# Edge counts narrowed to uint16 in SBUF before the indirect accumulate that builds the adjacency

A Trainium2 kernel in raw Bass, reviewed for correctness before it was run.

## The reference

~~~python
import numpy as np
import jax
import jax.numpy as jnp
def _softmax(x, axis=-1):
    return jax.nn.softmax(x, axis=axis)
def _gelu(x):
    return jax.nn.gelu(x, approximate=True)
def _silu(x):
    return jax.nn.silu(x)
def _sigmoid(x):
    return jax.nn.sigmoid(x)
def _layernorm(x, axis=-1, eps=1e-05):
    m = jnp.mean(x, axis=axis, keepdims=True)
    v = jnp.var(x, axis=axis, keepdims=True)
    return (x - m) / jnp.sqrt(v + eps)
def _scatter_add(tgt, idx, src, axis=0):
    return tgt.at[idx].add(src)
def _segment_sum(src, seg, n):
    return jax.ops.segment_sum(src, seg, n)
kernel_name = 'mk_gnn_ffn_d2_gnn_r16_c1856a'
def setup_inputs(seed: int=0):
    np.random.seed(seed)
    _w = jnp.asarray
    def _rec_inputs():
        import jax
        import jax.numpy as jnp
        _gk = jax.random.key(seed)
        x = -6.415e-05 + 1 * jax.random.normal(jax.random.fold_in(_gk, 1), (625, 1024), jnp.float32)
        _s = jax.random.randint(jax.random.fold_in(_gk, 2), (10000,), 0, 625, jnp.int32)
        _d = jax.random.randint(jax.random.fold_in(_gk, 3), (10000,), 0, 625, jnp.int32)
        _loop = jnp.arange(625, dtype=jnp.int32)
        src = jnp.concatenate([_s, _d, _loop])
        dst = jnp.concatenate([_d, _s, _loop])
        _o = jnp.argsort(dst, stable=True)
        src = src[_o]
        dst = dst[_o]
        edge_type_8 = jax.random.randint(jax.random.fold_in(_gk, 12), (20625,), 0, 8, jnp.int32)
        return (x, src, dst, edge_type_8)
    x, src, dst, edge_type_8 = _rec_inputs()
    def _L0_gnn_setup():
        import jax, jax.numpy as jnp
        import numpy as np
        N, D, R, E = (625, 1024, 8, 5000)
        def _rgcn(x, edge_index, edge_type, weight, root, bias):
            src, dst = (edge_index[0], edge_index[1])
            msgs = x[src]
            out = x @ root + bias
            n = x.shape[0]
            for r in range(weight.shape[0]):
                mask = (edge_type == r).astype(x.dtype)
                sums = jax.ops.segment_sum(msgs * mask[:, None], dst, num_segments=n)
                cnt = jax.ops.segment_sum(mask, dst, num_segments=n)
                mean = sums / jnp.maximum(cnt, 1.0)[:, None]
                out = out + mean @ weight[r]
            return out
        key = jax.random.key(seed)
        ks = jax.random.split(key, 8)
        s = 1.0 / np.sqrt(D)
        x = jax.random.normal(ks[0], (N, D), dtype=jnp.float32)
        edge_index = jax.random.randint(ks[1], (2, E), 0, N, dtype=jnp.int64)
        edge_type = jax.random.randint(ks[2], (E,), 0, R, dtype=jnp.int64)
        weight = jax.random.normal(ks[3], (R, D, D), dtype=jnp.float32) * s
        root = jax.random.normal(ks[4], (D, D), dtype=jnp.float32) * s
        bias = jnp.zeros((D,), dtype=jnp.float32)
        w_gate = jax.random.normal(ks[5], (2 * D, D), dtype=jnp.float32) * (1.0 / np.sqrt(2 * D))
        b_gate = jnp.zeros((D,), dtype=jnp.float32)
        return {'x': x, 'edge_index': edge_index, 'edge_type': edge_type, 'weight': weight, 'root': root, 'bias': bias, 'w_gate': w_gate, 'b_gate': b_gate}
    _L0_gnn_all = _L0_gnn_setup()
    _L0_gnn_in = {k: v for k, v in _L0_gnn_all.items() if k in ('weight', 'root', 'bias', 'w_gate', 'b_gate')}
    del _L0_gnn_all
    def _L0_ffn_setup():
        import jax, jax.numpy as jnp
        import numpy as np
        EPS = 1e-05
        key = jax.random.key(seed)
        kx, kw, kb = jax.random.split(key, 3)
        B, S, K, N = (8, 512, 1024, 1024)
        x = jax.random.normal(kx, (B, S, K), dtype=jnp.float32)
        W = jax.random.normal(kw, (N, K), dtype=jnp.float32) * 0.02
        weight_scale = jnp.maximum(jnp.max(jnp.abs(W), axis=1, keepdims=True) / 127.0, EPS)
        weight_int8 = jnp.clip(jnp.round(W / weight_scale), -128, 127).astype(jnp.int8)
        bias = jax.random.normal(kb, (N,), dtype=jnp.float32) * 0.01
        return {'x': x, 'weight_int8': weight_int8, 'weight_scale': weight_scale, 'bias': bias}
    _L0_ffn_all = _L0_ffn_setup()
    _L0_ffn_in = {k: v for k, v in _L0_ffn_all.items() if k in ('weight_int8', 'weight_scale', 'bias')}
    del _L0_ffn_all
    def _L1_gnn_setup():
        import jax, jax.numpy as jnp
        import numpy as np
        N = 1250
        E = 20000
        D_IN = 1024
        D_OUT = 1024
        key = jax.random.key(seed)
        k1, k2, k3, k4 = jax.random.split(key, 4)
        x = jax.random.normal(k1, (N, D_IN), dtype=jnp.float32)
        edge_index = jax.random.randint(k2, (2, E), 0, N, dtype=jnp.int64)
        W = jax.random.normal(k3, (D_OUT, D_IN), dtype=jnp.float32) * (1.0 / np.sqrt(D_IN))
        b = jax.random.normal(k4, (D_OUT,), dtype=jnp.float32) * 0.01
        return {'x': x, 'edge_index': edge_index, 'W': W, 'b': b}
    _L1_gnn_all = _L1_gnn_setup()
    _L1_gnn_in = {k: v for k, v in _L1_gnn_all.items() if k in ('W', 'b')}
    del _L1_gnn_all
    def _L1_ffn_setup():
        import math
        import jax, jax.numpy as jnp
        import numpy as np
        H = 1024
        F = 256
        E = 8
        TOP_K = 2
        CAP_FACTOR = 1.25
        MIN_CAP = 4
        SHARED_SCALE = 0.1
        def _top2_gating(logits, capacity):
            N, nE = logits.shape
            gates = jax.nn.softmax(logits, axis=-1)
            idx1 = jnp.argmax(gates, axis=-1)
            mask1 = jax.nn.one_hot(idx1, nE, dtype=gates.dtype)
            idx2 = jnp.argmax(gates * (1.0 - mask1), axis=-1)
            mask2 = jax.nn.one_hot(idx2, nE, dtype=gates.dtype)
            pos1 = jnp.cumsum(mask1, axis=0) - mask1
            mask1 = mask1 * (pos1 < capacity)
            pos2 = jnp.cumsum(mask2, axis=0) - mask2 + jnp.sum(mask1, axis=0, keepdims=True)
            mask2 = mask2 * (pos2 < capacity)
            g1 = jnp.sum(gates * mask1, axis=-1)
            g2 = jnp.sum(gates * mask2, axis=-1)
            denom = jnp.maximum(g1 + g2, jnp.finfo(gates.dtype).eps)
            g1, g2 = (g1 / denom, g2 / denom)
            loc1 = jnp.sum(pos1 * mask1, axis=-1).astype(jnp.int32)
            loc2 = jnp.sum(pos2 * mask2, axis=-1).astype(jnp.int32)
            oh1 = jax.nn.one_hot(loc1, capacity, dtype=gates.dtype)
            oh2 = jax.nn.one_hot(loc2, capacity, dtype=gates.dtype)
            combine = (g1[:, None] * mask1)[:, :, None] * oh1[:, None, :] + (g2[:, None] * mask2)[:, :, None] * oh2[:, None, :]
            dispatch = (combine > 0).astype(gates.dtype)
            return (combine, dispatch)
        key = jax.random.key(seed)
        ks = jax.random.split(key, 10)
        s_h = 1.0 / math.sqrt(H)
        s_f = 1.0 / math.sqrt(F)
        return {'hidden_states': jax.random.normal(ks[0], (2, 128, H), jnp.float32), 'router_w': jax.random.uniform(ks[1], (H, E), jnp.float32, -s_h, s_h), 'w1': jax.random.uniform(ks[2], (E, H, F), jnp.float32, -s_h, s_h), 'b1': jax.random.uniform(ks[3], (E, F), jnp.float32, -s_h, s_h), 'w2': jax.random.uniform(ks[4], (E, F, H), jnp.float32, -s_f, s_f), 'b2': jax.random.uniform(ks[5], (E, H), jnp.float32, -s_f, s_f), 'sw1': jax.random.uniform(ks[6], (H, F), jnp.float32, -s_h, s_h), 'sb1': jax.random.uniform(ks[7], (F,), jnp.float32, -s_h, s_h), 'sw2': jax.random.uniform(ks[8], (F, H), jnp.float32, -s_f, s_f), 'sb2': jax.random.uniform(ks[9], (H,), jnp.float32, -s_f, s_f)}
    _L1_ffn_all = _L1_ffn_setup()
    _L1_ffn_in = {k: v for k, v in _L1_ffn_all.items() if k in ('router_w', 'w1', 'b1', 'w2', 'b2', 'sw1', 'sb1', 'sw2', 'sb2')}
    del _L1_ffn_all
    return {'x': x, 'src': src, 'dst': dst, 'edge_type_8': edge_type_8, 'L0_gnn_weight': _L0_gnn_in['weight'], 'L0_gnn_root': _L0_gnn_in['root'], 'L0_gnn_bias': _L0_gnn_in['bias'], 'L0_gnn_w_gate': _L0_gnn_in['w_gate'], 'L0_gnn_b_gate': _L0_gnn_in['b_gate'], 'L0_ffn_weight_int8': _L0_ffn_in['weight_int8'], 'L0_ffn_weight_scale': _L0_ffn_in['weight_scale'], 'L0_ffn_bias': _L0_ffn_in['bias'], 'L1_gnn_W': _L1_gnn_in['W'], 'L1_gnn_b': _L1_gnn_in['b'], 'L1_ffn_router_w': _L1_ffn_in['router_w'], 'L1_ffn_w1': _L1_ffn_in['w1'], 'L1_ffn_b1': _L1_ffn_in['b1'], 'L1_ffn_w2': _L1_ffn_in['w2'], 'L1_ffn_b2': _L1_ffn_in['b2'], 'L1_ffn_sw1': _L1_ffn_in['sw1'], 'L1_ffn_sb1': _L1_ffn_in['sb1'], 'L1_ffn_sw2': _L1_ffn_in['sw2'], 'L1_ffn_sb2': _L1_ffn_in['sb2']}
def reference(x, src, dst, edge_type_8, L0_gnn_weight, L0_gnn_root, L0_gnn_bias, L0_gnn_w_gate, L0_gnn_b_gate, L0_ffn_weight_int8, L0_ffn_weight_scale, L0_ffn_bias, L1_gnn_W, L1_gnn_b, L1_ffn_router_w, L1_ffn_w1, L1_ffn_b1, L1_ffn_w2, L1_ffn_b2, L1_ffn_sw1, L1_ffn_sb1, L1_ffn_sw2, L1_ffn_sb2):
    import jax
    import jax.numpy as jnp
    def _L0_gnn_ref(x, edge_index, edge_type, weight, root, bias, w_gate, b_gate):
        import jax, jax.numpy as jnp
        import numpy as np
        N, D, R, E = (625, 1024, 8, 5000)
        def _rgcn(x, edge_index, edge_type, weight, root, bias):
            src, dst = (edge_index[0], edge_index[1])
            msgs = x[src]
            out = x @ root + bias
            n = x.shape[0]
            for r in range(weight.shape[0]):
                mask = (edge_type == r).astype(x.dtype)
                sums = jax.ops.segment_sum(msgs * mask[:, None], dst, num_segments=n)
                cnt = jax.ops.segment_sum(mask, dst, num_segments=n)
                mean = sums / jnp.maximum(cnt, 1.0)[:, None]
                out = out + mean @ weight[r]
            return out
        u = _rgcn(x, edge_index, edge_type, weight, root, bias)
        z = jnp.concatenate([u, x], axis=1) @ w_gate + b_gate
        h = jnp.tanh(u) * z + x * (1.0 - z)
        return h
    def _L0_ffn_ref(x, weight_int8, weight_scale, bias):
        import jax, jax.numpy as jnp
        import numpy as np
        EPS = 1e-05
        B, S, K = x.shape
        x2 = x.reshape(-1, K)
        x_scale = jnp.maximum(jnp.abs(x2).max() / 127.0, EPS)
        x_int8 = jnp.clip(jnp.round(x2 / x_scale), -128, 127).astype(jnp.int8)
        acc_i32 = jax.lax.dot_general(x_int8, weight_int8.T, dimension_numbers=(((1,), (0,)), ((), ())), preferred_element_type=jnp.int32)
        out = acc_i32.astype(jnp.float32) * x_scale * weight_scale.T
        out = out + bias
        return out.reshape(B, S, -1)
    def _L1_gnn_ref(x, edge_index, W, b):
        import jax, jax.numpy as jnp
        import numpy as np
        N = 1250
        E = 20000
        D_IN = 1024
        D_OUT = 1024
        num_nodes = x.shape[0]
        self_idx = jnp.arange(num_nodes, dtype=edge_index.dtype)
        ei = jnp.concatenate([edge_index, jnp.stack([self_idx, self_idx], axis=0)], axis=1)
        row, col = (ei[0], ei[1])
        h = jnp.einsum('nd,od->no', x, W) + b
        deg = jnp.zeros((num_nodes,), dtype=h.dtype).at[row].add(1.0)
        deg_inv_sqrt = deg ** (-0.5)
        norm = deg_inv_sqrt[row] * deg_inv_sqrt[col]
        msg = norm[:, None] * h[col]
        out = jax.ops.segment_sum(msg, row, num_segments=num_nodes)
        return out
    def _L1_ffn_ref(hidden_states, router_w, w1, b1, w2, b2, sw1, sb1, sw2, sb2):
        import math
        import jax, jax.numpy as jnp
        import numpy as np
        H = 1024
        F = 256
        E = 8
        TOP_K = 2
        CAP_FACTOR = 1.25
        MIN_CAP = 4
        SHARED_SCALE = 0.1
        def _top2_gating(logits, capacity):
            N, nE = logits.shape
            gates = jax.nn.softmax(logits, axis=-1)
            idx1 = jnp.argmax(gates, axis=-1)
            mask1 = jax.nn.one_hot(idx1, nE, dtype=gates.dtype)
            idx2 = jnp.argmax(gates * (1.0 - mask1), axis=-1)
            mask2 = jax.nn.one_hot(idx2, nE, dtype=gates.dtype)
            pos1 = jnp.cumsum(mask1, axis=0) - mask1
            mask1 = mask1 * (pos1 < capacity)
            pos2 = jnp.cumsum(mask2, axis=0) - mask2 + jnp.sum(mask1, axis=0, keepdims=True)
            mask2 = mask2 * (pos2 < capacity)
            g1 = jnp.sum(gates * mask1, axis=-1)
            g2 = jnp.sum(gates * mask2, axis=-1)
            denom = jnp.maximum(g1 + g2, jnp.finfo(gates.dtype).eps)
            g1, g2 = (g1 / denom, g2 / denom)
            loc1 = jnp.sum(pos1 * mask1, axis=-1).astype(jnp.int32)
            loc2 = jnp.sum(pos2 * mask2, axis=-1).astype(jnp.int32)
            oh1 = jax.nn.one_hot(loc1, capacity, dtype=gates.dtype)
            oh2 = jax.nn.one_hot(loc2, capacity, dtype=gates.dtype)
            combine = (g1[:, None] * mask1)[:, :, None] * oh1[:, None, :] + (g2[:, None] * mask2)[:, :, None] * oh2[:, None, :]
            dispatch = (combine > 0).astype(gates.dtype)
            return (combine, dispatch)
        B, S, h = hidden_states.shape
        x = hidden_states.reshape(-1, h)
        N = x.shape[0]
        capacity = min(max(MIN_CAP, math.ceil(TOP_K * CAP_FACTOR * N / E)), N)
        logits = x @ router_w
        combine, dispatch = _top2_gating(logits, capacity)
        expert_in = jnp.einsum('nec,nh->ech', dispatch, x)
        hmid = jax.nn.silu(jnp.einsum('ech,ehf->ecf', expert_in, w1) + b1[:, None, :])
        expert_out = jnp.einsum('ecf,efh->ech', hmid, w2) + b2[:, None, :]
        y = jnp.einsum('nec,ech->nh', combine, expert_out)
        shared = jax.nn.silu(x @ sw1 + sb1) @ sw2 + sb2
        out = y + SHARED_SCALE * shared
        return out.reshape(B, S, h)
    edge_index = jnp.stack([src, dst])
    x = x + _L0_gnn_ref(_layernorm(x, axis=-1), edge_index, edge_type_8, L0_gnn_weight, L0_gnn_root, L0_gnn_bias, L0_gnn_w_gate, L0_gnn_b_gate)
    x = x + _L0_ffn_ref(_layernorm(x, axis=-1)[None], L0_ffn_weight_int8, L0_ffn_weight_scale, L0_ffn_bias)[0]
    x = x + _L1_gnn_ref(_layernorm(x, axis=-1), edge_index, L1_gnn_W, L1_gnn_b)
    x = x + _L1_ffn_ref(_layernorm(x, axis=-1)[None], L1_ffn_router_w, L1_ffn_w1, L1_ffn_b1, L1_ffn_w2, L1_ffn_b2, L1_ffn_sw1, L1_ffn_sb1, L1_ffn_sw2, L1_ffn_sb2)[0]
    return x
_drawn_inputs = setup_inputs
def setup_inputs(seed=0):
    import zlib
    import numpy as np
    out = dict(_drawn_inputs(seed))
    spreads = {'L0_gnn_bias': (0.0, 0.1), 'L0_gnn_b_gate': (0.0, 0.1)}
    factors = {'L0_ffn_bias': 8.0,
     'L1_gnn_b': 8.0,
     'L1_ffn_b1': 45.286,
     'L1_ffn_b2': 6.239,
     'L1_ffn_sw1': 8.0,
     'L1_ffn_sb1': 30.413,
     'L1_ffn_sw2': 8.0,
     'L1_ffn_sb2': 51.225}
    for name, (base, spread) in spreads.items():
        noise = np.random.default_rng([zlib.crc32(name.encode()), seed]).standard_normal(out[name].shape)
        drawn = base * np.exp(spread * noise) if base else spread * noise
        out[name] = jnp.asarray(drawn.astype(out[name].dtype))
    for name, factor in factors.items():
        out[name] = (out[name] * factor).astype(out[name].dtype)
    return out
~~~

## The kernel before

This version passed the check below.

Parts that the change does not touch are left out, as marked.

~~~python
from contextlib import ExitStack
import numpy as np
import concourse.bass as bass
from concourse import mybir
F32 = mybir.dt.float32
F32R = mybir.dt.float32r
BF16 = mybir.dt.bfloat16
I32 = mybir.dt.int32
U16 = mybir.dt.uint16
I8 = mybir.dt.int8
ALU = mybir.AluOpType
ACT = mybir.ActivationFunctionType
AX = mybir.AxisListType.X
N, D, R, E = 625, 1024, 8, 20625
P, C = 125, 5
NPAD = 626
HV = ((0, 314), (314, 312))
HX = D + 2
TH = HX // 3
RI = R * N
TILES = 164
TG = 4
HR = 112
NG = TILES // TG
DUMMY = N * RI
ACCN = 128 * 24544
EARLIER = 1024.0
CAP = 196
HC = CAP // 2
NS = 8 * CAP
NSP = NS + 2 * C * 128
NS7 = 7 * CAP
EPS = 1e-5
MAGIC = 12582912.0
RT = 10
SW = 2048
NHE = 8
NB = 8
WINDOWS = {(0, 1): (0, 2, 4, 6), (1, 0): (0, 1, 2, 4, 5, 6), (1, 1): (0, 2, 4), (2, 0): (2, 4, 6), (2, 1): (0, 2, 4, 6),
           (8, 0): (), (8, 1): ()}
SOLE = 5
ROWS = [[(slice(0, 128), c * P, 128)] for c in range(C - 1)] + [[(slice(0, 112), 500, 112), (slice(112, P), 612, 13)]]
HALF = (slice(0, 512), slice(512, D))
LV = ((0, 250), (250, 124), (374, 252))
LATE = [(R - 2, 0), (R - 1, 0), (R - 2, 1), (R - 2, 2), (R - 1, 1), (R - 1, 2)]
ORDER = [(r, q) for r in range(R - 2) for q in range(3)] + LATE
UNITS = [*range(1, R + 1), 0]
FAST = (4, 5, 6, 7, 8)
KINDS = ("b11", "t2", "t3", "t1", "t4", "b21", "b22")
FL = 4 * len(KINDS)
KEYS_IN_FAST = {u: (3, 10, 17, 24) for u in FAST}
S_IN = ((1, 1), (2, 0))
# ... lines 53 to 96 left out
def gnn_ffn_kernel(nc, x, src, dst, typ, w_root, w_rel, w_gate, w_gnn, w_e1, w_e2, w_s1, w_s2, w_int8,
                   rbias, gbias, wscale, fbias, nbias, router, b1, b2, out):
    hd = nc.dram_tensor("h_scratch", (R, 128, C * HX), F32, kind="Internal").ap()
    xed = nc.dram_tensor("xe_scratch", (NSP, D), F32, kind="Internal").ap()
    eod = nc.dram_tensor("eo_scratch", (NS7 + 128, D), F32, kind="Internal").ap()
    atld = nc.dram_tensor("at_scratch", (C, P, N), F32, kind="Internal").ap()
    keyd = nc.dram_tensor("key_scratch", (2 * HR, 128), F32, kind="Internal").ap()
    accd = [nc.dram_tensor(f"adj_scratch{i}", (ACCN, 1), U16, kind="Internal").ap() for i in range(2)]
    keyflat = keyd.rearrange("t q -> (t q)")
    with ExitStack() as ctx:
        def sb(name, shape, dt, where=ctx):
            return where.enter_context(nc.sbuf_tensor(name, shape, dt))
# ... lines 109 to 111 left out
        xqT = sb("xqT", [128, 8, N], BF16, phx)
        phx.close()
        gh = sb("gh", [P, C, D], F32R, phx)
        gl = sb("gl", [P, C, D], F32R, phx)
        phx.close()
        S7 = sb("S7", [HC, 2, N], F32R, phx)
        phx.close()
        hsm, hsh, hsl = (sb(n, [128, 2, NPAD], t, phx) for n, t in (("hsm", F32), ("hsh", F32R), ("hsl", F32R)))
        hm, hh, hl = (sb(n, [128, 2, 2, CAP], t, phx) for n, t in (("hm", F32), ("hh", F32R), ("hl", F32R)))
        SI = sb("SI", [128, 2, C], I32, phx)
# ... lines 122 to 130 left out
        MK = sb("MK", [P, 2, C, 8], F32, phx)
# ... lines 132 to 134 left out
        comb = sb("comb", [P, C, 9], F32, phx)
        phx.close()
        xTh = sb("xTh", [128, 8, NPAD], F32R)
        xTl = sb("xTl", [128, 8, NPAD], F32R)
# ... lines 139 to 141 left out
        Sx = sb("Sx", [128, 10, 4, P], F32R, phx)
        phx.close()
        U128 = sb("U", [128, C, D], F32)
        stage = sb("stage", [128, 2, SW], F32)
        rh = sb("rh", [128, RT, 512], F32R)
        rl = sb("rl", [128, RT, 512], F32R)
        EOs = sb("EOs", [HC, 3, D], F32, phx)
        phx.close()
        stageC = sb("stageC", [128, SW], F32, phx)
        V2 = sb("V2", [128, 2, 512], F32, phx)
        phx.close()
        AT128 = sb("AT", [128, C, N], F32R)
        stageE = sb("stageE", [128, SW], F32, phx)
        phx.close()
        BA128 = sb("BA", [128, D], F32)
        BB128 = sb("BB", [128, D], F32)
        ident = sb("ident", [128, 128], F32)
        identb = sb("identb", [128, 128], BF16)
        onesf = sb("onesf", [128, 128], F32)
        st = sb("st", [P, C, 2, 6], F32)
        mv = sb("mv", [P, C, 2], F32)
        sm = sb("sm", [P, 8, C], F32)
        epst = sb("epst", [P, 1], F32)
        magt = sb("magt", [P, 1], F32)
        deg = sb("deg", [P, 4, C], F32)
        many = sb("many", [1, 1], I32)
        qs = sb("qs", [P, 8], F32)
        ex = sb("ex", [P, 4], F32)
        triu = sb("triu", [128, 128], F32)
        wt8 = sb("wt8", [P, 8], F32)
        dms = sb("dms", [128, 2 * C], F32)
        dms7 = sb("dms7", [128, 1], F32)
        rw = sb("rw", [128, 8, 8], F32)
        rwh = sb("rwh", [128, 8, 8], F32R)
        rwl = sb("rwl", [128, 8, 8], F32R)
        b1s = sb("b1s", [128, 9, 2], F32)
        V3 = sb("V3", [128, 2, 512], F32, phx)
        phx.close()
        W8a = sb("W8a", [128, 4, D // 4], I32)
        ps = ctx.enter_context(nc.psum_tensor("ps", [128, NB, 512], F32))
        ph1 = ExitStack()
        Atot128 = sb("Atot", [128, C, N], F32, ph1)
        sb("hole1", [128, NHE * 514 - C * N], F32, ph1)
        acb1 = sb("acb1", [128, C * N], F32, ph1)
        He2 = sb("He2", [P, 2, 512], F32, ph1)
        crow = sb("crow", [1, N], F32, ph1)
        sb("hole2", [P, 9851 - NHE * 514 - C * N - 1024 - N], F32, ph1)
        Ar128 = sb("Ar", [128, 2, C, N], F32R, ph1)
        ph1.close()
        ph0 = ExitStack()
        He = sb("He", [128, NHE, 514], F32, ph0)
        V5 = sb("V5", [128, 512], F32, phx)
        phx.close()
        er = [sb(f"er{i}", [128, 2, 128], I32, ph0) for i in range(3)]
        kr0 = sb("kr0", [HR, 2, 128], F32, ph0)
        kr1 = sb("kr1", [HR, 2, 128], F32, ph0)
        kc = sb("kc", [128, TILES], F32, ph0)
        KR = sb("KR", [128, 4, TG * 128], F32, ph0)
        EQ = sb("EQ", [128, TG, TG * 128], BF16, ph0)
        later = sb("later", [128, (2 * TG - 1) * 128], BF16, ph0)
        cnt = sb("cnt", [128, TILES], F32, ph0)
        kd1 = sb("kd1", [128, TILES], F32, ph0)
        idx = sb("idx", [128, TILES], I32, ph0)
        dum = sb("dum", [128, TG], F32, ph0)
        Z = sb("Z", [128, 1534], F32, ph0)
        Sy = sb("Sy", [128, 6, 4, P], F32R, ph0)
        stageD = sb("stageD", [128, SW], F32, ph0)
        ph0.close()
        ph3 = ExitStack()
        uTh = sb("uTh", [128, 8, NPAD], F32R, ph3)
        uTl = sb("uTl", [128, 8, NPAD], F32R, ph3)
        sb("hole3", [P, 2 * C * D - 16 * NPAD], F32, ph3)
        X128 = sb("X", [128, C, D], F32, ph3)
        ph3.close()
        U, AT, BA, BB, Atot, Ar, X = (t[0:P] for t in (U128, AT128, BA128, BB128, Atot128, Ar128, X128))
        ph4 = ExitStack()
        sb("hole4", [128, 3 * C * D], F32, ph4)
        W8b = sb("W8b", [128, 4, D // 4], I32, ph4)
        ph4.close()
        ph5 = ExitStack()
        xeh = sb("xeh", [128, 2, 8, CAP], F32R, ph5)
        xel = sb("xel", [128, 2, 8, CAP], F32R, ph5)
        ph5.close()
        G = sb("G", [128, 2 * C, D], F32, ph5)
        ph5.close()
        lgT = BA[0:8, 0:N]
        row_most = sm[:].rearrange("p a c -> p (a c)")[:, 4 * C:5 * C + 1]
        cn = st[:].rearrange("p c a b -> p (c a b)")[:, 0:R * C].rearrange("p (r c) -> p r c", r=R)
        value_of, counts, known = {}, [], []
        def if_many(e, name, over, rare):
            if known:
                e.br_cmp(e.value_load(many[0:1, 0:1]), 0, f"no_large_counts_{name}", f"large_counts_{name}", "IS_EQ").branch_hint(over)
                with nc.body(f"large_counts_{name}", valid_engines=[e.engine]):
                    rare()
                    e.br(f"no_large_counts_{name}")
                nc.switch_bb(f"no_large_counts_{name}")
            else:
                rare()
        def count(name, step=1):
            counts.append(Count(ctx.enter_context(nc.semaphore(name)), value_of, step))
            return counts[-1]
        def at(*event):
            return value_of[event] if known else value_of.get(event, (None, 0))
        product = count("products_done")
        a_hi, v_lo = count("act_high_parts"), count("dve_low_parts")
        a_row, v_row, p_row = count("act_done"), count("dve_done"), count("pool_done")
        a_out, v_out = count("act_evicted"), count("dve_evicted")
        f_pe, f_dve = count("many_products"), count("many_dve")
        g_pe, g_dve = count("rest_products"), count("rest_dve")
        d_group = [count(f"weights{i}", 16) for i in range(5)]
        d_x = [count(f"x_in{c}", 16) for c in range(C)]
        d_edge, d_key = count("edges_in", 16), count("keys_out", 16)
        d_ba, d_bb = count("row_a_in", 16), count("row_b_in", 16)
        d_zero, d_slot = [count(f"adj_zeroed{i}", 16) for i in range(2)], count("slots_zeroed", 16)
        d_kr = [count(f"key_rows{i}", 16) for i in range(4)]
        d_kr_first = [count(f"first_key_rows{i}", 16) for i in range(4)]
        d_acc = [count(f"adj_added{i}", 16) for i in range(2)]
        d_both = [count(f"adj_both{i}", 16) for i in range(2)]
        d_he = [count(f"h_out{i}", 16) for i in range(NHE)]
        d_adj = [count(f"adj_in{i}", 16) for i in range(2)]
        d_adj_first = [count(f"adj_first{i}", 16) for i in range(2)]
        d_xc = [count(f"x_again{c}", 16) for c in range(C)]
        d_fb = [count(f"x_plus_fbias{c}", 16) for c in range(C)]
        d_fa, d_fh, d_ft, d_gr = (count(f"{n}", 16) for n in ("many_adj", "many_h", "many_rest", "rest_in"))
        d_sm, d_b2, d_w8 = count("router_in", 16), count("b2_in", 16), count("int8_in", 16)
        d_sc = count("slots_filled", 16)
        d_xe = [count(f"slots_in{i}", 16) for i in range(4)]
        d_eo = [count(f"expert_out{i}", 16) for i in range(3)]
        d_g = [count(f"expert_back{i}", 16) for i in range(2 * C)]
        d_out, d_pad = count("out_stored", 16), count("u_rows_in", 16)
        banks = Banks()
        groups, tiles, tile, vacant, latest = [], [], {}, [], {}
# ... lines 274 to 346 left out
        def step(i):
            return range(i, i + C) if i in in_h else range(i, i + 1)
        def high_parts(e, on, to, split):
            i = split[0]
            while i < len(tiles) and step(i)[-1] < to:
                s, h, _ = places(i)
                on.wait_ge(*at(*tiles[i][0]))
# ... lines 354 to 358 left out
            split[0] = i
        def low_parts(e, on, to, split):
            i = split[0]
            while i < len(tiles) and step(i)[-1] < to:
                s, h, l = places(i)
                on.wait_ge(*at("hi", i))
                e.tensor_tensor(l, s, h.bitcast(F32), ALU.subtract).then_inc(*v_lo.up(*[("lo", t) for t in step(i)]))
                i = step(i)[-1] + 1
            split[0] = i
        adj_zeros = [[t.rearrange("(p a b) o -> p a (b o)", p=128, a=8)[:, a, :] for a in range(8)] for t in accd]
        adder = lambda g: g % 2 if g >= SOLE else 0
        zeros = []
        xev = xed[0:NS, :].rearrange("r d -> (r d)").rearrange("(p q) -> p q", p=128)
        for a in range(0, NS * D // 128, 1534):
            n = min(1534, NS * D // 128 - a)
            zeros.append((xev[:, a:a + n], Z[:, 0:n]))
        zeros.append((eod[NS7:NS7 + 128, :], Z[:, 0:D]))
# ... lines 376 to 386 left out
        sums = [slice(0, 4 * P), slice(4 * P, N)]
        adjacency = lambda r, i: bass.AP(accd[i].tensor, r * N, [[RI, 128], [P * RI, C], [1, N]])
        acb = [a.bitcast(U16)[:, 0:C * N] for a in (AT128[:].rearrange("p c i -> p (c i)"), acb1[:])]
        acr = [a.rearrange("p (c i) -> p c i", c=C) for a in acb]
        counts_in = acb1[:].rearrange("p (c i) -> p c i", c=C)
        flat = Atot128[:].rearrange("p c i -> p (c i)")
        ar_flat = lambda b: Ar128[:, b, :, :].rearrange("p c i -> p (c i)")
        PARTS = [(slice(2, TH), slice(0, TH - 2)), (slice(0, TH), slice(TH - 2, 2 * TH - 2)), (slice(0, TH), slice(2 * TH - 2, D))]
# ... lines 395 to 399 left out
        def sync(e, on):
            def load(g):
# ... lines 402 to 407 left out
                if name[0] == "h":
                    for c in range(C):
                        on.wait_ge(*at("h_out", name[1], min(name[2], 1), c))
                if name in (("e1", 2, 0), ("e2", 0, 0, 0)):
                    on.wait_ge(*at("slots_in", 0, 1))
                to = place[where][:, 0:n * width]
                if name[0] == "h":
                    to = to.rearrange("p (k n) -> p k n", k=n)
                e.dma_start(to, source).then_inc(*d_group[where].up(("loaded", g)))
            first = lambda *name: tiles[tile[name]][0][1]
            def rows_in(to, c, sem, *events):
                for place, row, n in ROWS[c]:
                    e.dma_start(to[place, c, :], x[row:row + n, :]).then_inc(*sem.up(*events))
            rows_in(U128, 0, d_x[0], ("x", 0))
            rows_in(U128, 1, d_x[1], ("x", 1))
# ... lines 423 to 435 left out
            for g in range(2, first("h", 0, 0, 0)):
# ... lines 437 to 454 left out
                if 6 <= g < 8:
                    on.wait_ge(*at("Z"))
                    for a in range(4 * (g - 6), 4 * (g - 5)):
                        e.dma_start(adj_zeros[1][a], Z[:].bitcast(U16)).then_inc(*d_zero[1].up(("adj zero", 1)))
                if 16 <= g < 16 + len(zeros):
                    on.wait_ge(*at("Z"))
# ... lines 461 to 504 left out
        def tensor(e, on):
# ... lines 506 to 557 left out
            def keys_turned(c):
                if c == 1:
                    b, freed = banks.take(("keys",), ("key columns",))
                    for g in range(2):
                        on.wait_ge(*at("key rows"))
                        for ev in freed:
                            on.wait_ge(*at(*ev))
                        rows = (HR, TILES - HR)[g]
                        e.transpose(ps[:, b, g * HR:g * HR + rows], kr1[0:rows, g, :], ident[0:rows, 0:rows]).then_inc(*product.up(("keys turned",)))
                    banks.drop(("keys",))
# ... lines 568 to 979 left out
        def scalar(e, on):
            split = [0]
            def h_store(u, c, hf):
                n = out_no[u, c, hf]
                on.wait_ge(*at("he", u, c, hf))
                if hf == 0:
                    to, rows = h_of(u - 1)[:, c, 0:514], He[:, n % NHE, :]
                else:
                    to, rows = h_of(u - 1)[:, c, 514:HX], He[:, n % NHE, 2:514]
                e.dma_start(to, rows).then_inc(*d_he[n % NHE].up(("he slot", n), ("h_out", u - 1, hf, c)))
            def h_copy(u, c, hf, b, *ready):
                n = out_no[u, c, hf]
# ... lines 992 to 996 left out
            def fast_between(i):
                for u in FAST:
# ... lines 999 to 1022 left out
                    if i - F0[u] == 39:
                        for c in (0, 2, 4):
                            h_store(u, c, 1)
            def highs(to):
                while split[0] < to and split[0] < len(tiles):
                    i = split[0]
                    fast_between(i)
                    high_parts(e, on, step(i)[-1] + 1 if step(i)[-1] < to else i, split)
                    if split[0] == i:
                        break
# ... lines 1033 to 1191 left out
            def logits(v):
                v0, vn = LV[v]
                vv = min(vn, N - v0)
                on.wait_ge(*at("logits", v))
                on.wait_ge(*at("g low", C - 1, 1))
# ... lines 1197 to 1271 left out
        def vector(e, on):
            split = [0]
            def summed(u, kind, h, a, b, to, *ready):
                for ev in ready:
                    on.wait_ge(*at(*ev))
                cols = slice(1024 * h, 1024 * h + 1024)
                e.tensor_tensor(place[to][:, cols], place[a][:, cols], place[b][:, cols], ALU.add).then_inc(*v_row.up(("made", u, kind, h)))
            def split_off(u, kind, h):
                return [(part, tile["fast", u, kind, 2 * h + j]) for part in ("hi", "lo") for j in range(2)]
# ... lines 1281 to 1313 left out
            def fast_after(i):
                for u in FAST:
# ... lines 1316 to 1325 left out
                    if i - F0[u] == 7:
                        summed(u, "t3", 1, 1, 2, 1, ("made", u, "t1", 1))
                        summed(u, "t4", 1, 3, 4, 3, ("loaded", of["b21"]), *split_off(u, "t2", 1))
            def lows(to):
                while split[0] < to and split[0] < len(tiles):
                    i = split[0]
                    if step(i)[-1] >= to:
                        break
                    fast_before(i)
# ... lines 1335 to 1378 left out
                s, y, a, f = (sm[:, i, c:c + 1] for i in range(4))
                on.wait_ge(*at(name, "root", c))
                e.reciprocal(y, s).then_inc(*v_row.up((name, "y", c)))
                on.wait_ge(*at(name, "y", c))
                e.scalar_tensor_tensor(out=a, in0=mv[:, c, 1:2], scalar=EPS, in1=y, op0=ALU.add, op1=ALU.mult).then_inc(*v_row.up((name, "a", c)))
                on.wait_ge(*at(name, "a", c))
                e.scalar_tensor_tensor(out=a, in0=a, scalar=-0.5, in1=y, op0=ALU.mult, op1=ALU.mult).then_inc(*v_row.up((name, "b", c)))
                on.wait_ge(*at(name, "b", c))
                e.scalar_tensor_tensor(out=f, in0=a, scalar=1.5, in1=y, op0=ALU.add, op1=ALU.mult).then_inc(*v_row.up((name, "f", c)))
                on.wait_ge(*at(name, "f", c))
                if shift:
                    e.scalar_tensor_tensor(out=a, in0=mv[:, c, 0:1], scalar=-1.0, in1=f, op0=ALU.mult, op1=ALU.mult).then_inc(*v_row.up((name, "shift", c)))
                else:
                    for ev in ready:
                        on.wait_ge(*at(*ev))
                    e.tensor_scalar(U[:, c, :], source[:, c, :], mv[:, c, 0:1], f, ALU.subtract, ALU.mult).then_inc(*v_row.up((name, "norm", c)))
            def turned(name, c, th, tl, quarters=(0, 1)):
                for q in quarters:
                    b = banks.of[name, "turn", c, q]
                    h, l = (t[:, 4 * q:4 * q + 4, c * P:(c + 1) * P] for t in (th, tl))
                    on.wait_ge(*at(name, "hi", c, q))
                    e.tensor_tensor(l, ps[:, b, 0:4 * P].rearrange("p (k n) -> p k n", k=4), h.bitcast(F32), ALU.subtract).then_inc(
                        *v_out.up((name, "lo", c, q)))
            def measured(c):
                stats("n1", c, 0, U, ("x", c))
                stats("n1", c, 1, U)
                begin("n1", c)
            def normed(c):
                finish("n1", c, U, False)
            def key_window(g):
                cols = slice(g * TG, (g + 1) * TG)
                on.wait_ge(*at("kr", g))
                on.wait_ge(*at("key columns"))
                on.wait_ge(*at("later"))
                if g:
                    on.wait_ge(*at("cnt", g - 1))
                for j in range(TG):
                    t, j0 = g * TG + j, (TG - 1 - j) * 128
                    e.scalar_tensor_tensor(out=EQ[:, j, :], in0=KR[:, g % 4, :], scalar=kc[:, t:t + 1], in1=later[:, j0:j0 + TG * 128],
                                           op0=ALU.is_equal, op1=ALU.mult, accum_out=cnt[:, t:t + 1]).then_inc(*v_row.up(("equal", g), ("cnt", g)))
                on.wait_ge(*at("kd"))
                on.wait_ge(*at("cnt", g))
                e.scalar_tensor_tensor(out=kd1[:, cols], in0=cnt[:, cols], scalar=EARLIER, in1=kd1[:, cols], op0=ALU.is_lt, op1=ALU.mult).then_inc(
                    *v_row.up(("kd first", g)))
                on.wait_ge(*at("kd first", g))
                e.tensor_tensor(idx[:, cols], kd1[:, cols], dum[:], ALU.add).then_inc(*v_row.up(("idx", g)))
            e.memset(epst[:], EPS).then_inc(*v_row.up())
            e.memset(magt[:], MAGIC).then_inc(*v_row.up(("eps",)))
            e.memset(U128[96:128, C - 1, :], 0.0).then_inc(*v_row.up(("last rows zero",)))
            measured(0)
            measured(1)
            normed(0)
            normed(1)
            lows(2)
            turned("n1", 0, xTh, xTl)
            lows(4)
            turned("n1", 1, xTh, xTl)
            lows(6)
            on.wait_ge(*at("edges"))
            e.scalar_tensor_tensor(out=kr0[:], in0=er[0][0:HR], scalar=float(RI), in1=er[1][0:HR], op0=ALU.mult, op1=ALU.add).then_inc(
                *v_row.up(("key place",)))
            on.wait_ge(*at("key place"))
            e.scalar_tensor_tensor(out=kr1[:], in0=er[2][0:HR], scalar=float(N), in1=kr0[:], op0=ALU.mult, op1=ALU.add).then_inc(
                *v_row.up(("key sum",)))
            lows(8)
            measured(2)
            normed(2)
            for c in range(2, C):
                if c + 1 < C:
                    measured(c + 1)
                turned("n1", c, xTh, xTl)
                if c + 1 < C:
                    normed(c + 1)
                if c == 3:
                    on.wait_ge(*at("keys turned"))
                    e.tensor_copy(kc[:], ps[:, banks.of["keys",], 0:TILES]).then_inc(*v_out.up(("key columns",)))
                    on.wait_ge(*at("key columns"))
                    on.wait_ge(*at("dum"))
                    e.tensor_tensor(kd1[:].rearrange("p (g t) -> p g t", t=TG), kc[:].rearrange("p (g t) -> p g t", t=TG),
                                    dum[:].unsqueeze(1).broadcast_to([128, NG, TG]), ALU.subtract).then_inc(*v_row.up(("kd",)))
            lows(10)
            on.wait_ge(*at("ident"))
            e.tensor_copy(identb[:], ident[:]).then_inc(*v_row.up(("identb",)))
            on.wait_ge(*at("n1", "f", C - 1))
            e.tensor_tensor(norm1[:, 0, :].unsqueeze(2), mv[:, :, 0:1], sm[:, 3, :].unsqueeze(2), ALU.mult).then_inc(*v_row.up(("first shift",)))
            e.tensor_scalar(norm1[:, 1, :], sm[:, 3, :], -1.0, None, ALU.mult).then_inc(*v_row.up())
            e.tensor_scalar(norm1[:, 2, :], sm[:, 3, :], 1.0, None, ALU.add).then_inc(*v_row.up())
            on.wait_ge(*at("first shift"))
            e.tensor_scalar(norm1[:, 3, :], norm1[:, 0, :], -1.0, None, ALU.mult).then_inc(*v_row.up(("first kept",)))
# ... lines 1468 to 1497 left out
            def spread(r, q, c):
                b, (cols, to) = banks.of["spread", r, q, c], PARTS[q]
                on.wait_ge(*at("spread", r, q, c))
                if q == 0:
# ... lines 1502 to 1505 left out
                for hf in range(2):
                    on.wait_ge(*at(*(("u", r, c, q) if r else ("u", 0, c, hf))))
                e.scalar_tensor_tensor(out=U[:, c, to], in0=ps[0:P, b, cols], scalar=rc[:, r, c:c + 1], in1=U[:, c, to],
                                       op0=ALU.mult, op1=ALU.add).then_inc(*v_out.up(("u", r + 1, c, q)))
            for r, q in ORDER[:-2]:
# ... lines 1511 to 1581 left out
            def extremes(hf):
                on.wait_ge(*at("x1", C - 1, hf))
                e.tensor_reduce(ex[:, hf:hf + 1], X[:, C - 1, HALF[hf]], AX, ALU.max).then_inc(*v_row.up(("extremes", hf)))
                e.tensor_reduce(ex[:, 2 + hf:3 + hf], X[:, C - 1, HALF[hf]], AX, ALU.min).then_inc(*v_row.up(("extremes", hf)))
            for n in range(15):
                lows(Z0 + RT + n + 1)
# ... lines 1588 to 1631 left out
            def rounded(c):
                on.wait_ge(*at("q magic", c))
                on.wait_ge(*at("used", tile["gate", 1, 7]))
                e.tensor_scalar(xq[:, c, :], U[:, c, :], -MAGIC, 127.0, ALU.add, ALU.min).then_inc(*v_row.up(("q", c)))
            def quantised(c):
                pb = ps[:, banks.of["q", c], :].bitcast(BF16)
# ... lines 1638 to 1777 left out
            e.scalar_tensor_tensor(out=ga[6][:], in0=pos[:, 0, :, :], scalar=float(CAP), in1=MK[:, 0, :, :], op0=ALU.is_lt, op1=ALU.mult).then_inc(
                *v_row.up(("kept 1",)))
            e.tensor_scalar(tot[:, 0, 0, :], off[:, 0, C, :], float(CAP), None, ALU.min).then_inc(*v_row.up(("taken",)))
            on.wait_ge(*at("taken"))
            e.tensor_tensor(pos[:, 1, :, :], pos[:, 1, :, :], tot[:, 0, 0, :].unsqueeze(1).broadcast_to([P, C, 8]), ALU.add).then_inc(*v_row.up(("pos 2",)))
# ... lines 1783 to 1801 left out
            on.wait_ge(*at("slot 7 or none"))
            e.tensor_scalar(SI7[:].rearrange("p k c -> p (k c)"), sif[:], dms7[:, 0:1], None, ALU.min).then_inc(*v_row.up(("SI7",)))
            e.tensor_tensor(p7[:].unsqueeze(2), sv[:].rearrange("p k c n -> p (k c) n")[:, :, 7:8], dms[0:P].unsqueeze(2), ALU.add).then_inc(*v_row.up(("p7s",)))
            on.wait_ge(*at("p7s"))
            e.tensor_tensor(p7[:, 0:C], p7[:, 0:C], p7[:, C:2 * C], ALU.min).then_inc(*v_row.up(("p7",)))
            middle(8, 0, (hsm, hsh, hsl), ("gnn end",))
            lows(S1 + RT)
# ... lines 1809 to 1843 left out
            def slots(n):
                for j in range(2):
                    for k4 in range(2):
                        ks, cols = slice(4 * k4, 4 * k4 + 4), slice(j * HC, (j + 1) * HC)
                        on.wait_ge(*at("xeh", n, j, k4))
                        e.tensor_tensor(xel[:, n % 2, ks, cols], ps[:, banks.of["slots", n, j, k4], 0:4 * HC].rearrange("p (k n) -> p k n", k=4),
                                        xeh[:, n % 2, ks, cols].bitcast(F32), ALU.subtract).then_inc(*v_out.up(("xel", n, j, k4)))
            def routed_in(n):
                for t in range(4):
# ... lines 1853 to 1960 left out
            for ev in rest_starts:
                on.wait_ge(*at(*ev))
            for hf in range(2):
                on.wait_ge(*at("g products", hf, C - 1))
                for c in range(C):
                    e.scalar_tensor_tensor(out=X[:, c, HALF[hf]], in0=ps[0:P, banks.of["rest", c], :], scalar=deg[:, 3, c:c + 1], in1=X[:, c, HALF[hf]],
                                           op0=ALU.mult, op1=ALU.add).then_inc(*g_dve.up(("g x", hf)))
            on.wait_ge(*at("g x", 1))
        def pool(e, on):
            loose = dict(allow_small_or_imprecise_dtypes=True)
            e.memset(onesf[:], 1.0).then_inc(*p_row.up(("ones",)))
            for i in range(3):
                e.memset(er[i][:], 0).then_inc(*p_row.up(("er zero", i)))
            on.wait_ge(*at("ones"))
            e.affine_select(out=ident[:], in_=onesf[:], pattern=[[-1, 128]], compare_op=ALU.is_equal, fill=0.0, base=0,
                            channel_multiplier=1).then_inc(*p_row.up(("ident",)))
            e.memset(Z[:], 0.0).then_inc(*p_row.up(("Z",)))
            e.memset(He[:], 0.0).then_inc(*p_row.up(("he zero",)))
            on.wait_ge(*at("he zero"))
            e.memset(He[:, :, 0:1], 1.0).then_inc(*p_row.up(("he edge",)))
            on.wait_ge(*at("n1", "norm", 1))
            e.memset(later[:], 1.0).then_inc(*p_row.up(("later ones",)))
            on.wait_ge(*at("later ones"))
            e.affine_select(out=later[:], in_=later[:], pattern=[[1, (2 * TG - 1) * 128]], compare_op=ALU.is_ge, fill=EARLIER, base=(1 - TG) * 128,
                            channel_multiplier=-1).then_inc(*p_row.up(("later",)))
            e.iota(dum[:], pattern=[[128, TG]], base=DUMMY, channel_multiplier=1, **loose).then_inc(*p_row.up(("dum",)))
            e.affine_select(out=triu[:], in_=onesf[:], pattern=[[1, 128]], compare_op=ALU.is_gt, fill=0.0, base=0,
                            channel_multiplier=-1).then_inc(*p_row.up(("triu",)))
            e.iota(wt8[:], pattern=[[-1, 8]], base=8, channel_multiplier=0, **loose).then_inc(*p_row.up(("wt8",)))
            e.iota(dms7[:], pattern=[[0, 1]], base=NS7, channel_multiplier=1, **loose).then_inc(*p_row.up())
            e.iota(dms[:], pattern=[[128, 2 * C]], base=NS, channel_multiplier=1, **loose).then_inc(*p_row.up(("dms",)))
            for c in range(C):
                on.wait_ge(*at("x", c))
            on.wait_ge(*at("Z"))
            for place in adj_zeros[0][0:2]:
                e.dma_start(place, Z[:].bitcast(U16)).then_inc(*d_zero[0].up(("adj zero", 0)))
            on.wait_ge(*at("key sum"))
            e.affine_select(out=kr1[:, 1, :], in_=kr1[:, 1, :], pattern=[[-1, 128]], compare_op=ALU.is_ge, fill=float(DUMMY + TG * 128),
                            base=E - HR * 128 - 1, channel_multiplier=-128).then_inc(*p_row.up(("key rows",)))
            for place in adj_zeros[0][2:]:
                e.dma_start(place, Z[:].bitcast(U16)).then_inc(*d_zero[0].up(("adj zero", 0)))
            for g in range(NG):
                to = adder(g)
                on.wait_ge(*at("idx", g))
                on.wait_ge(*at("cnt", g))
                on.wait_ge(*at("adj zero", to))
                if any(adder(b) == to for b in range(g)):
                    on.wait_ge(*at("added", max(b for b in range(g) if adder(b) == to)))
                for n in range(g * TG, (g + 1) * TG):
                    e.indirect_dma_start(accd[to], bass.IndirectOffsetOnAxis(ap=idx[:, n:n + 1], axis=0), cnt[:, n:n + 1], None,
                                         compute_op=ALU.add).then_inc(*d_acc[to].up(("added", g)))
            def second_adder(r):
                on.wait_ge(*at("acb first", r))
                e.dma_start(acr[r % 2], adjacency(r, 1), accum_op=ALU.add).then_inc(*d_both[r % 2].up(("acb", r)))
            def total(r):
                arf = ar_flat(r % 2).bitcast(F32)
                on.wait_ge(*at("adj", r))
                if r == 0:
                    on.wait_ge(*at("slot zero"))
                    for hf in range(2):
                        for c in range(C):
                            on.wait_ge(*at("h_out", R - 1, hf, c))
                    e.tensor_copy(flat, arf).then_inc(*p_row.up(("total", r)))
                else:
                    on.wait_ge(*at("total", r - 1))
                    e.tensor_tensor(flat, flat, arf, ALU.add).then_inc(*p_row.up(("total", r)))
            for r in range(2):
                on.wait_ge(*at("added", NG - 2))
                on.wait_ge(*at("added", NG - 1))
                for c in (0, 2, 4):
                    on.wait_ge(*at("he", FAST[-1], c, 1))
                for j in range(4):
                    on.wait_ge(*at("lo", tile["fast", FAST[-1], "b22", j]))
                e.dma_start(acr[r], adjacency(r, 0)).then_inc(*d_adj_first[r].up(("acb first", r)))
            for r in range(2):
                second_adder(r)
            for r in range(R):
                total(r)
                if r + 2 < R:
                    second_adder(r + 2)
            for c in range(C):
                on.wait_ge(*(at("loop", c - 1) if c else at("total", R - 1)))
                e.tensor_tensor(Atot[:, c, c * P:(c + 1) * P], Atot[:, c, c * P:(c + 1) * P], ident[0:P, 0:P], ALU.add).then_inc(
                    *p_row.up(("loop", c), ("self loops",)))
            on.wait_ge(*at("flag"))
            with e.If(e.value_load(many[0:1, 0:1])):
                many_pool(e, Waiter(e))
            for c in range(C):
                on.wait_ge(*at("n2", "norm", c))
                on.wait_ge(*at("n2", "mv", c))
                if c == C - 1:
                    on.wait_ge(*at("extremes", 1))
                for place, _, n in ROWS[c]:
                    e.dma_start(X128[place, c, :], fbias.partition_broadcast(n), accum_op=ALU.add).then_inc(*d_fb[c].up(("x plus fbias", c)))
# ... lines 2055 to 2062 left out
            for c in range(C):
                for k in range(2):
# ... lines 2065 to 2067 left out
                    on.wait_ge(*at("u rows"))
                    e.indirect_dma_start(xed, bass.IndirectOffsetOnAxis(ap=SI[:, k, c:c + 1], axis=0), U128[:, c, :], None).then_inc(*d_sc.up(("filled",)))
            def slots_in(n):
                for j in range(2):
# ... lines 2072 to 2078 left out
            for i, g in enumerate(gathered):
# ... lines 2080 to 2082 left out
                for ev in (("slots turned", 6, 1, 1), ("slots turned", 7, 1, 1), ("in", 8, 1, 1, 3), ("T7 turned",), ("SI7",), ("slot zero",)):
                    on.wait_ge(*at(*ev))
                e.indirect_dma_start(g, None, eod, bass.IndirectOffsetOnAxis(ap=SI7[:, k, c:c + 1], axis=0)).then_inc(*d_g[i].up(("back", i)))
            for c in range(1, C):
                on.wait_ge(*at("back scaled", c))
# ... lines 2088 to 2151 left out
def _program(nc, arrays):
    args = {n: nc.dram_tensor(f"in_{n}", a.shape, mybir.dt.from_np(a.dtype), kind="ExternalInput").ap()
            for n, a in arrays.items()}
    out = nc.dram_tensor("out_0", (N, D), F32, kind="ExternalOutput").ap()
# ... lines 2156 to 2193 left out
~~~

## The change

The edge counts of each key window are converted on the vector engine from fp32 to uint16, after being capped at 1024. The indirect accumulating DMAs then add uint16 values into uint16 adjacency scratch without a dtype cast in flight. The new `cnt16` tile takes no extra SBUF, because it lies over the edge staging tiles, which are finished once the keys are computed. The pool queue waits for the narrowed counts instead of the fp32 ones.

~~~diff
--- before.py
+++ after.py
@@ -190,8 +190,10 @@
         ph1.close()
         ph0 = ExitStack()
         He = sb("He", [128, NHE, 514], F32, ph0)
         V5 = sb("V5", [128, 512], F32, phx)
+        phx.close()
+        cnt16 = sb("cnt16", [128, TILES], U16, phx)
         phx.close()
         er = [sb(f"er{i}", [128, 2, 128], I32, ph0) for i in range(3)]
         kr0 = sb("kr0", [HR, 2, 128], F32, ph0)
         kr1 = sb("kr1", [HR, 2, 128], F32, ph0)
@@ -1419,8 +1421,9 @@
                 on.wait_ge(*at("kd"))
                 on.wait_ge(*at("cnt", g))
                 e.scalar_tensor_tensor(out=kd1[:, cols], in0=cnt[:, cols], scalar=EARLIER, in1=kd1[:, cols], op0=ALU.is_lt, op1=ALU.mult).then_inc(
                     *v_row.up(("kd first", g)))
+                e.tensor_scalar(cnt16[:, cols], cnt[:, cols], EARLIER, None, ALU.min).then_inc(*v_row.up(("count", g)))
                 on.wait_ge(*at("kd first", g))
                 e.tensor_tensor(idx[:, cols], kd1[:, cols], dum[:], ALU.add).then_inc(*v_row.up(("idx", g)))
             e.memset(epst[:], EPS).then_inc(*v_row.up())
             e.memset(magt[:], MAGIC).then_inc(*v_row.up(("eps",)))
@@ -2001,14 +2004,14 @@
                 e.dma_start(place, Z[:].bitcast(U16)).then_inc(*d_zero[0].up(("adj zero", 0)))
             for g in range(NG):
                 to = adder(g)
                 on.wait_ge(*at("idx", g))
-                on.wait_ge(*at("cnt", g))
+                on.wait_ge(*at("count", g))
                 on.wait_ge(*at("adj zero", to))
                 if any(adder(b) == to for b in range(g)):
                     on.wait_ge(*at("added", max(b for b in range(g) if adder(b) == to)))
                 for n in range(g * TG, (g + 1) * TG):
-                    e.indirect_dma_start(accd[to], bass.IndirectOffsetOnAxis(ap=idx[:, n:n + 1], axis=0), cnt[:, n:n + 1], None,
+                    e.indirect_dma_start(accd[to], bass.IndirectOffsetOnAxis(ap=idx[:, n:n + 1], axis=0), cnt16[:, n:n + 1], None,
                                          compute_op=ALU.add).then_inc(*d_acc[to].up(("added", g)))
             def second_adder(r):
                 on.wait_ge(*at("acb first", r))
                 e.dma_start(acr[r % 2], adjacency(r, 1), accum_op=ALU.add).then_inc(*d_both[r % 2].up(("acb", r)))
~~~

## The check

The check is the build for the chip, then a run in the instruction-level simulator with its race detector on. The run must end, and the outputs must be finite and agree with the reference within bounds. The ways it can end:

A. it passes
B. a data race: two accesses to the same memory (SBUF, PSUM or DRAM) that nothing orders, a PSUM bank conflict among them
C. a semaphore race: a wait that different increments can meet, or an increment or clear that is not ordered with a wait and can change what the wait sees
D. deadlock or hang: instructions wait on each other for ever, whether the build finds the cycle, the simulator stops, or the run times out
E. NaN or inf turns up in an output or on the way
F. wrong values: finite, but they differ from the reference by more than the check allows
G. a read of memory that was never written or still holds another tile's data, or an access out of bounds
H. the build refuses the kernel: no space, an operand or instruction that the hardware rules do not allow, or a check of the builder such as low-precision accumulation
I. the chip stops the program with an error

## The review, before the run

**Numerics.** A first occurrence has `cnt` below 1024, so `ALU.min` with `EARLIER` leaves it unchanged. A later occurrence is sent to a dummy slot through `kd1`. One dummy slot receives at most 41 × 1024 = 41984, which fits uint16. Small integers convert exactly from fp32. Safe.

**Operands.** `tensor_scalar(..., EARLIER, None, ALU.min)` has the same form as the existing `tot` line. The output is in SBUF, so the PSUM write-dtype rule does not apply. A uint16-to-uint16 accumulate already exists in `second_adder`, and the indirect form previously did the same add with a cast. A build refusal is unlikely.

**Semaphores.** The new instruction adds one `v_row` increment and records `("count", g)`. Values come from `Count`, so later waits move with it. `cnt` is read after `on.wait_ge(*at("cnt", g))`. Pool waits for `("idx", g)` and `("count", g)`, both behind the write. No wait cycle is added.

**Against `er`.** `cnt16` is 164 × 2 = 328 bytes per partition at the start of `er[0]`. The vector engine waits for `("key place")`, which marks the last read of `er[0]`, before any window. The pool memset should be ordered through the edge load and `("edges")`. Safe.

**Against `acb1`.** `hole1` pads to NHE·514 floats, so `acb1` overlaps `er[0]` and `cnt16`. Its first load waits for `("added", NG - 2)` and `("added", NG - 1)`. These cover both adders, and each adder's earlier groups are chained. Safe.

**Against `V5`.** This is the place to trust least. `V5` is [128, 512] fp32, 2048 bytes, over `er[0]` and `er[1]`. The change closes `phx` after `V5` and then allocates `cnt16`, so allocation restarts at `V5`'s first byte. `cnt16` therefore covers `V5` floats 0 to 81. Window g's four counts are bytes 8g to 8g+7, which are `V5` columns 2g and 2g+1. Without the extra close, `cnt16` would have started at byte 2048, over the dead `er[2]`.

The lines that use `V5` are hidden, but the layout points to scratch of the fast units. `V2`, `V3` and `V5` are all overlays on memory whose owners are idle during those units. The load into `acb1` also waits for `at("he", FAST[-1], c, 1)`, which fits values live until the last fast unit.

`KEYS_IN_FAST = {u: (3, 10, 17, 24) for u in FAST}` gives 5 × 4 = 20 windows inside those units. `WINDOWS` lists 20 more, out of 41 in all. So about half of the counts are written while `V5` is in use.

Ordering fails in two directions:
- A `V5` write in a fast unit must follow the DMA reads of earlier `cnt16` columns. Those reads are complete only at `("added", g)`. Pool can lag, since each group waits for the same adder's previous group. `key_window` never waits for `added`, and before the change `V5` had no reason to.
- A later `cnt16` write must follow the last read of `V5` columns 2g and 2g+1. No wait was added for that either.

Even windows 0 to 19, computed before the fast units, lack a visible semaphore path from the DMA read back to the first `V5` write.

If the detector missed it, the adjacency would receive halves of fp32 bit patterns, or `h` would contain counts. Both are finite wrong values. The detector should report the unordered DMA read and engine write first.

A pass would require `V5` to be unused or to have hidden waits on the adds. Neither is likely, given its separate overlay and the old pool code reading only `cnt`.

Chances: A 12%, B 76%, C 1%, D 1%, E 1%, F 6%, G 1%, H 2%, I 0%.

Forecast: B

## The result

The version read memory that it had not written, or went out of bounds.

~~~text
RuntimeError: Attempt to read data for sbuf tensor cnt16 (id: 88) accessed memory that's potentially conflicting with
  - V5 (line 108, 
~~~

## The repair

A later version passed the same check. Against the failing version:

~~~diff
--- before.py
+++ after.py
@@ -186,18 +186,19 @@
         He2 = sb("He2", [P, 2, 512], F32, ph1)
         crow = sb("crow", [1, N], F32, ph1)
         sb("hole2", [P, 9851 - NHE * 514 - C * N - 1024 - N], F32, ph1)
         Ar128 = sb("Ar", [128, 2, C, N], F32R, ph1)
         ph1.close()
         ph0 = ExitStack()
         He = sb("He", [128, NHE, 514], F32, ph0)
         V5 = sb("V5", [128, 512], F32, phx)
         phx.close()
+        sb("hole5", [128, 512], F32, phx)
         cnt16 = sb("cnt16", [128, TILES], U16, phx)
         phx.close()
         er = [sb(f"er{i}", [128, 2, 128], I32, ph0) for i in range(3)]
         kr0 = sb("kr0", [HR, 2, 128], F32, ph0)
         kr1 = sb("kr1", [HR, 2, 128], F32, ph0)
         kc = sb("kc", [128, TILES], F32, ph0)
         KR = sb("KR", [128, 4, TG * 128], F32, ph0)
         EQ = sb("EQ", [128, TG, TG * 128], BF16, ph0)
         later = sb("later", [128, (2 * TG - 1) * 128], BF16, ph0)
~~~

## Why

The fault is in the allocation of `cnt16`:

- `V5 = sb("V5", [128, 512], F32, phx)` is followed by the added `phx.close()`, which gives its space back before `cnt16` is made.
- `cnt16 = sb("cnt16", [128, TILES], U16, phx)` therefore starts again at V5's first byte.

V5 takes 512 × 4 = 2048 bytes per partition and `cnt16` takes 164 × 2 = 328. So `cnt16` covers V5 floats 0 to 81. The four counts of window g are bytes 8g to 8g+7, which are V5 columns 2g and 2g+1.

In the code shown, `cnt16` has one writer, the `e.tensor_scalar(cnt16[:, cols], ...)` of `key_window`. Its one reader is the `indirect_dma_start` on the pool queue. Pool waits for `("count", g)` first, and both accesses cover all 128 partitions. Every byte that the DMA reads has therefore been written by `cnt16` before the read.

Yet the tool says that a read of `cnt16` "accessed memory that's potentially conflicting with" V5. If ownership is followed byte by byte, one order fits:

1. The vector engine writes the counts of a window.
2. Some instruction writes V5 over those bytes.
3. The DMA of that window reads them, and they now belong to V5.

Step 2 has room to happen. The DMA of group g also waits for `("added", ...)` of the same adder's previous group, so pool may lag behind the windows. In the lines shown, the only later user of this memory that waits directly for the adds is the load into `acb1`.

The repair is one line, `sb("hole5", [128, 512], F32, phx)`. It takes V5's 2048 bytes again before `cnt16`, which therefore starts at byte 2048. The three `er` tiles take 1024 bytes each, so `cnt16` now lies in `er[2]`, bytes 2048 to 2375, and shares nothing with V5.

The lines shown support that this place is free in time:

- The last read of `er[2]` shown is the instruction that records `("key sum")`. Pool waits for it before it records `("key rows")`, the transposes wait for that, and `("key columns")` follows them. `key_window` waits for `("key columns")`.
- `acb1` overlaps V5 and still covers the new place. Its first load waits for `("added", NG - 2)` and `("added", NG - 1)`, which are groups 39 and 40, one for each adder.

So the repair cures the fault: it removes the shared bytes and leaves the check in force. The cap, the conversion to uint16, the `("count", g)` event and the pool wait are unchanged, and the later version passed with them.

The evidence does not settle which group's DMA was refused or which V5 write took the bytes. The lines that use V5 are left out, the message is cut off, and "potentially" may mean that the checker judges more coarsely than by bytes.

## On a chip

Yes, if a V5 write falls between the counting and the DMA. The bytes of `cnt16` are bytes of V5, so the DMA would add halves of fp32 patterns into the adjacency, and a late count could equally damage a V5 value still in use. This rests on the address arithmetic of the code; no chip run is shown.

## The review in hindsight

The review named the cause: `cnt16` over V5, with pool's DMA read unordered against V5's writes. It also computed the place, byte 2048 over `er[2]`, that the repair uses. It chose the wrong letter, B, and gave G 1%.

The step that went wrong is "The detector should report the unordered DMA read and engine write first." It assumed, without checking, that the race detector speaks before the check on who owns the bytes. The sentence that opens the same paragraph, "If the detector missed it", went straight to wrong values and left that check out.

The review's own order of events pointed to G. It had counts written by `key_window`, then V5 written over them, then the DMA reading `cnt16`. At that read the bytes hold another tile's data, which is how G is worded. Two differently named tensors at one address make an ownership check a candidate beside the race detector, and the 1% did not reflect that.

## What to carry to other kernels

When a small tile is placed over existing memory by closing and reopening an allocation stack, work out its byte range and list every tensor that covers those bytes, the one just closed included. For each, find the wait that puts the new tile's last read, here a DMA that can lag, before the other's next write, and the wait that puts the other's last access before the new tile's first write. Where two named tensors share bytes without such a wait, the simulator may refuse the read as another tensor's data instead of reporting a race. A hole of the right size can cure this by moving the tile onto memory already finished with; check the later users of that memory in the same way.
